# A change to a kernel

A Trainium2 kernel in raw Bass. Each change is traced through the code before it is run; then its result is given, and at the end why.

## The inputs

From the reference program:

~~~python
kernel_name = 'mk_adaln_ffn_d1_seqx_r2_8be9c0'
_drawn_inputs = setup_inputs
def setup_inputs(seed: int=0):
    np.random.seed(seed)
    _w = jnp.asarray
    def _rec_inputs():
        import jax
        import jax.numpy as jnp
        _rk = jax.random.key(seed)
        x = -7.109e-05 + 0.9999 * jax.random.normal(jax.random.fold_in(_rk, 1), (64, 128, 2048), jnp.float32)
        _lenS = 128 - jax.random.randint(jax.random.fold_in(_rk, 7), (64,), 0, max(1, 128 // 4) + 1, jnp.int32)
        _lenS2 = 128 - jax.random.randint(jax.random.fold_in(_rk, 8), (64,), 0, max(1, 128 // 4) + 1, jnp.int32)
        itok_B_0_15 = jax.random.randint(jax.random.fold_in(_rk, 11), (64,), 0, 16, jnp.int32)
        return (x, itok_B_0_15)
    x, itok_B_0_15 = _rec_inputs()
    def _L0_cond_setup():
        import jax, jax.numpy as jnp
        import numpy as np
        B, C, T = (64, 128, 2048)
        S, D = (16, 128)
        key = jax.random.key(seed)
        k1, k2, k3 = jax.random.split(key, 3)
        x = jax.random.normal(k1, (B, C, T), dtype=jnp.float32)
        condition = jax.random.randint(k2, (B,), 0, S, dtype=jnp.int64)
        bound = float(np.sqrt(6.0 / C))
        weights = jax.random.uniform(k3, (S, C, D), dtype=jnp.float32, minval=-bound, maxval=bound)
        return {'x': x, 'condition': condition, 'weights': weights}
    _L0_cond_all = _L0_cond_setup()
    _L0_cond_in = {k: v for k, v in _L0_cond_all.items() if k in ('weights',)}
    del _L0_cond_all
    def _L0_ffn_setup():
        import jax, jax.numpy as jnp
        import numpy as np
        K_TOP = 8
        key = jax.random.key(seed)
        k1, k2, k3 = jax.random.split(key, 3)
        B, S, H, E = (4, 2048, 2048, 64)
        hidden_states = jax.random.normal(k1, (B, S, H), dtype=jnp.float32)
        router_weight = jax.random.normal(k2, (E, H), dtype=jnp.float32)
        router_bias = jnp.zeros((E,), dtype=jnp.float32)
        expert_bias = jax.random.normal(k3, (E, H), dtype=jnp.float32) * 0.1
        return {'hidden_states': hidden_states, 'router_weight': router_weight, 'router_bias': router_bias, 'expert_bias': expert_bias}
    _L0_ffn_all = _L0_ffn_setup()
    _L0_ffn_in = {k: v for k, v in _L0_ffn_all.items() if k in ('router_weight', 'router_bias', 'expert_bias')}
    del _L0_ffn_all
    return {'x': x, 'itok_B_0_15': itok_B_0_15, 'L0_cond_weights': _L0_cond_in['weights'], 'L0_ffn_router_weight': _L0_ffn_in['router_weight'], 'L0_ffn_router_bias': _L0_ffn_in['router_bias'], 'L0_ffn_expert_bias': _L0_ffn_in['expert_bias']}
def setup_inputs(seed=0):
    import zlib
    import numpy as np
    out = dict(_drawn_inputs(seed))
    spreads = {'L0_ffn_router_bias': (0.0, 0.1)}
    factors = {}
    for name, (base, spread) in spreads.items():
        noise = np.random.default_rng([zlib.crc32(name.encode()), seed]).standard_normal(out[name].shape)
        drawn = base * np.exp(spread * noise) if base else spread * noise
        out[name] = jnp.asarray(drawn.astype(out[name].dtype))
    for name, factor in factors.items():
        out[name] = (out[name] * factor).astype(out[name].dtype)
    return out
~~~

## The kernel

This version passes the check below.

~~~python
from contextlib import ExitStack
import concourse.bass as bass
from concourse import mybir
F32 = mybir.dt.float32
F32R = mybir.dt.float32r
I32 = mybir.dt.int32
ALU = mybir.AluOpType
ACT = mybir.ActivationFunctionType
AX = mybir.AxisListType
P = 128
PIECE = 512
LOWEST = -3.0e38
XRING = 8
UNROLL = 4
TURNED = 1
def adaln_router(nc, x, condition, weights, router_weight, router_bias, expert_bias, out):
    B, C, T = x.shape
    S, _, D = weights.shape
    E = router_weight.shape[0]
    PIECES = T // PIECE
    SLOTS = 2 * PIECES
    BLOCKS = PIECE // P
    TB = T // P
    HALF = T // 2
    PH = PIECES // 2
    PLAIN = PIECES - 1
    RUN = P
    GROUPS = C // 32
    LOOPS = B // 2 // UNROLL - 1
    assert C == P and D == P and E == 64 and B % (2 * UNROLL) == 0 and PIECES == 4
    with ExitStack() as ctx:
        def sb(name, shape, dt=F32):
            return ctx.enter_context(nc.sbuf_tensor(name, shape, dt))
        def bank(name):
            return ctx.enter_context(nc.psum_tensor(name, [P, PIECE], F32))
        def sem(name):
            return ctx.enter_context(nc.semaphore(name))
        ident = sb("ident", [P, P])
        cond_sb = sb("cond_sb", [1, B], I32)
        bias_sb = sb("bias_sb", [P, E])
        router_hl = sb("router_hl", [P, TB, 2, E], F32R)
        expert_hl = sb("expert_hl", [P, T], F32R)
        w_all_hl = sb("w_all_hl", [P, 2, S, D], F32R)
        x_sb = sb("x_sb", [P, XRING, T])
        x_turn = sb("x_turn", [P, 2, 2, GROUPS, RUN])
        x_hi = sb("x_hi", [P, 2, T], F32R)
        x_lo = sb("x_lo", [P, 2, T], F32R)
        out_sb = sb("out_sb", [P, 2, T])
        w_sb = sb("w_sb", [P, 4, D])
        w_hl = sb("w_hl", [P, 8, 2, D], F32R)
        xt_hi = sb("xt_hi", [P, 2, BLOCKS, 2, P], F32R)
        xt_lo = sb("xt_lo", [P, 2, BLOCKS, 2, P], F32R)
        kept_t_hi = sb("kept_t_hi", [P, 2, 2, P], F32R)
        kept_t_lo = sb("kept_t_lo", [P, 2, 2, P], F32R)
        w_sum = sb("w_sum", [P, 2, 2])
        zt_sb = sb("zt_sb", [P, 2, P])
        z_sb = sb("z_sb", [P, 2, E])
        logits = sb("logits", [P, 2, E])
        rest = sb("rest", [P, 2, E])
        top8 = sb("top8", [P, 2, 8])
        neg_max = sb("neg_max", [P, 2])
        e_all = sb("e_all", [P, 2, E])
        e_rest = sb("e_rest", [P, 2, E])
        e_kept = sb("e_kept", [P, 2, E])
        sums = sb("sums", [P, 2, 2])
        inv_sums = sb("inv_sums", [P, 2, 2])
        kept_twice = sb("kept_twice", [P, 2, 2, E])
        w_all = out_sb[:, 0, :].rearrange("p (s d) -> p s d", s=S)
        expert_sb = out_sb[:, 1, :]
        router_sb = x_sb[0:E, XRING - 1, :]
        xt_ps = [bank(f"xt_ps{i}") for i in range(4)]
        p_ps = [bank(f"p_ps{i}") for i in range(2)]
        zt_ps = bank("zt_ps")
        scores_ps = bank("scores_ps")
        z_ps = scores_ps[:, 0:4 * E]
        logits_ps = scores_ps[:, 4 * E:6 * E]
        kept_t_ps = scores_ps[:, 0:2 * P]
        x_loaded = [sem(f"x_loaded{i}") for i in range(XRING)]
        first_half_loaded = [sem(f"first_half_loaded{i}") for i in range(2)]
        x_turn_loaded = [sem(f"x_turn_loaded{i}") for i in range(2)]
        out_stored = [sem(f"out_stored{i}") for i in range(2)]
        router_loaded = sem("router_loaded")
        w_loaded = sem("w_loaded")
        expert_loaded = sem("expert_loaded")
        bias_loaded = sem("bias_loaded")
        cond_loaded = sem("cond_loaded")
        ident_zero = sem("ident_zero")
        ident_ready = sem("ident_ready")
        router_in_ps = sem("router_in_ps")
        router_hi_ready = sem("router_hi_ready")
        router_ready = sem("router_ready")
        expert_hi_ready = sem("expert_hi_ready")
        expert_ready = sem("expert_ready")
        w_all_hi_ready = sem("w_all_hi_ready")
        w_all_ready = sem("w_all_ready")
        x_lo_ready = sem("x_lo_ready")
        xt_in_ps = sem("xt_in_ps")
        relaid_in_ps = sem("relaid_in_ps")
        xt_hi_ready = sem("xt_hi_ready")
        xt_lo_ready = sem("xt_lo_ready")
        p_ready = sem("p_ready")
        finished = sem("finished")
        routed = sem("routed")
        x_hi_ready = sem("x_hi_ready")
        w_hl_ready = sem("w_hl_ready")
        w_ready = sem("w_ready")
        zt_ready = sem("zt_ready")
        z_in_ps = sem("z_in_ps")
        z_ready = sem("z_ready")
        logits_in_ps = sem("logits_in_ps")
        logits_ready = sem("logits_ready")
        top8_ready = sem("top8_ready")
        rest_ready = sem("rest_ready")
        neg_max_ready = sem("neg_max_ready")
        exp_ready = sem("exp_ready")
        e_kept_ready = sem("e_kept_ready")
        inv_ready = sem("inv_ready")
        kept_ready = sem("kept_ready")
        w_sum_ready = sem("w_sum_ready")
        kept_t_in_ps = sem("kept_t_in_ps")
        kept_t_hi_ready = sem("kept_t_hi_ready")
        kept_t_ready = sem("kept_t_ready")
        def is_loop(m):
            return not isinstance(m, int)
        def wait(eng, s, value):
            if is_loop(value) or value > 0:
                eng.wait_ge(s, value)
        def steps(eng, step):
            for j in range(-UNROLL, 0):
                i = UNROLL + j
                step(0, j, True, i >= 1, i >= 2)
            with eng.Fori(0, LOOPS) as m:
                for j in range(UNROLL):
                    step(m, j, True, True, True)
            step(LOOPS, 0, False, True, True)
            step(LOOPS, 1, False, False, True)
        def first(m, o):
            return not is_loop(m) and 4 * m + o == 0
        def loads(m, o, r):
            return 16 * (m + (2 * o + r) // XRING + 1)
        block = ctx.enter_context(nc.Block())
        @block.sync
        def _(sp):
            def load(m, o, r):
                b = 8 * m + 2 * o + r
                wait(sp, finished, PIECES * (b - XRING + 1))
                place = (2 * o + r) % XRING
                sp.dma_start(x_sb[:, place, :], x[b, :, :]).then_inc(x_loaded[place], 16)
            def store(m, o, r):
                b = 8 * m + 2 * o + r
                for h in range(2):
                    sp.wait_ge(finished, PIECES * b + PH * (h + 1))
                    sp.dma_start(out[b, :, h * HALF:(h + 1) * HALF],
                                 out_sb[:, r, h * HALF:(h + 1) * HALF]).then_inc(out_stored[r], 16)
            x_pairs = x.rearrange("(i r) (g c) t -> i c (r g) t", r=2, c=32)
            def load_turned(m, o):
                i = 4 * m + o
                wait(sp, relaid_in_ps, 2 * (i - 1))
                for a in range(GROUPS):
                    t0 = TURNED * PIECE + a * RUN
                    sp.dma_start(x_turn[32 * a:32 * (a + 1), o % 2, :, :, :].rearrange("p r g s -> p (r g) s"),
                                 x_pairs[i, :, :, t0:t0 + RUN]).then_inc(x_turn_loaded[o % 2], 16)
            sp.dma_start(router_sb, router_weight).then_inc(router_loaded, 16)
            for h, landed in ((0, first_half_loaded), (1, x_loaded)):
                for r in range(2):
                    cols = slice(h * HALF, (h + 1) * HALF)
                    sp.dma_start(x_sb[:, r, cols], x[r, :, cols]).then_inc(landed[r], 16)
                if h == 0:
                    load_turned(0, 0)
            sp.dma_start(cond_sb[:, :], condition).then_inc(cond_loaded, 16)
            sp.dma_start(w_all, weights.rearrange("s c d -> c s d")).then_inc(w_loaded, 16)
            load(0, 1, 0)
            load(0, 1, 1)
            load_turned(0, 1)
            sp.dma_start(bias_sb[:, :], router_bias.to_broadcast([P, E])).then_inc(bias_loaded, 16)
            for r in range(2):
                sp.dma_start(expert_sb[r * E:(r + 1) * E, :], expert_bias).then_inc(expert_loaded, 16)
            load(0, 2, 0)
            load(0, 2, 1)
            load_turned(0, 2)
            sp.wait_ge(router_in_ps, 1)
            for r in range(2):
                load(0, 3, r)
                if r == 0:
                    load_turned(0, 3)
                store(0, 0, r)
            with sp.Fori(0, LOOPS) as m:
                for i in range(UNROLL, 2 * UNROLL):
                    for r in range(2):
                        load(m, i, r)
                        if r == 0:
                            load_turned(m, i)
                        store(m, i - 3, r)
            for o in range(1, UNROLL):
                for r in range(2):
                    store(LOOPS, o, r)
            for s in out_stored:
                sp.wait_ge(s, 16 * B)
        @block.tensor
        def _(pe):
            def transposes(m, o, v):
                r, n = v % 2, v // 2
                if n == TURNED:
                    return
                if first(m, o) and n == 0:
                    pe.wait_ge(first_half_loaded[r], 16)
                if n == (PH if first(m, o) else 0):
                    pe.wait_ge(x_loaded[(2 * o + r) % XRING], loads(m, o, r))
                wait(pe, xt_lo_ready, SLOTS * (4 * m + o) + v - 3)
                for q in range(BLOCKS):
                    c0 = n * PIECE + q * P
                    last = pe.transpose(xt_ps[v % 4][:, q * P:(q + 1) * P],
                                        x_sb[:, (2 * o + r) % XRING, c0:c0 + P], ident[:, :])
                last.then_inc(xt_in_ps, 1)
            def route(m, o, n):
                i = 4 * m + o
                if n == 0:
                    wait(pe, zt_ready, i)
                pe.wait_ge(xt_lo_ready, SLOTS * i + 2 * n + 2)
                for q in range(BLOCKS):
                    t = n * BLOCKS + q
                    for xt in (xt_hi, xt_lo):
                        last = pe.matmul(zt_ps[:, 0:2 * P],
                                         router_hl[:, t, :, :].rearrange("p a e -> p (a e)"),
                                         xt[:, n % 2, q, :, :].rearrange("p r c -> p (r c)"),
                                         start=(t == 0 and xt is xt_hi),
                                         stop=(t == TB - 1 and xt is xt_lo))
                last.then_inc(routed, 1)
            def turn_z(m, o):
                i = 4 * m + o
                wait(pe, kept_t_ready, i)
                wait(pe, logits_ready, i)
                pe.wait_ge(zt_ready, i + 1)
                for r in range(2):
                    last = pe.transpose(z_ps[:, r * 2 * E:(r + 1) * 2 * E], zt_sb[:, r, :], ident[:, :])
                last.then_inc(z_in_ps, 1)
            def score(m, o):
                i = 4 * m + o
                pe.wait_ge(w_ready, 2 * i + 2)
                pe.wait_ge(z_ready, i + 1)
                for r in range(2):
                    last = pe.matmul(logits_ps[:, r * E:(r + 1) * E], w_sb[:, (2 * o + r) % 4, :],
                                     z_sb[:, r, :], start=True, stop=True)
                last.then_inc(logits_in_ps, 1)
            def turn_kept(m, o):
                i = 4 * m + o
                pe.wait_ge(kept_ready, 2 * i + 2)
                for r in range(2):
                    last = pe.transpose(kept_t_ps[:, r * P:(r + 1) * P],
                                        kept_twice[:, r, :, :].rearrange("p a e -> p (a e)"), ident[:, :])
                last.then_inc(kept_t_in_ps, 1)
            def project(m, o, v):
                r, n = v // PIECES, v % PIECES
                b = 8 * m + 2 * o + r
                pe.wait_ge(x_lo_ready, PIECES * b + n + 1)
                wait(pe, finished, PIECES * b + n - 1)
                acc = p_ps[n % 2][:, :]
                cols = slice(n * PIECE, (n + 1) * PIECE)
                w = w_hl[:, (2 * o + r) % 8, :, :]
                if n == 0:
                    pe.wait_ge(w_hl_ready, b + 1)
                pe.matmul(acc, w[:, 0, :], x_hi[:, r, cols], start=True, stop=False)
                pe.matmul(acc, w[:, 0, :], x_lo[:, r, cols], start=False, stop=False)
                pe.matmul(acc, w[:, 1, :], x_hi[:, r, cols], start=False, stop=False)
                if v == 0:
                    pe.wait_ge(kept_t_ready, 4 * m + o + 1)
                pe.matmul(acc, kept_t_hi[:, o % 2, r, :], expert_hl[:, cols], start=False, stop=False)
                pe.matmul(acc, kept_t_lo[:, o % 2, r, :], expert_hl[:, cols],
                          start=False, stop=True).then_inc(p_ready, 1)
            pe.wait_ge(ident_ready, 1)
            pe.wait_ge(router_loaded, 16)
            for t in range(TB):
                q = t % (TB // 2)
                if t // BLOCKS == TURNED:
                    block_of_router = router_sb[:, TURNED * PIECE:(TURNED + 1) * PIECE].rearrange(
                        "e (k j) -> e j k", k=P)[:, t % BLOCKS, :]
                else:
                    block_of_router = router_sb[:, t * P:(t + 1) * P]
                last = pe.transpose(p_ps[t // (TB // 2)][:, q * E:(q + 1) * E], block_of_router, ident[0:E, 0:E])
            last.then_inc(router_in_ps, 1)
            def step(m, j, new, mid, old):
                i = UNROLL + j
                for v in range(SLOTS):
                    if new:
                        transposes(m, i, v)
                    if mid and v == 3:
                        score(m, i - 1)
                    if mid and v == 7:
                        turn_kept(m, i - 1)
                    if old:
                        if i == 2 and v == 0:
                            pe.wait_ge(expert_ready, 1)
                        project(m, i - 2, v)
                    if mid and v == 1:
                        turn_z(m, i - 1)
                    if mid and v == 0:
                        route(m, i - 1, PIECES - 1)
                    if new and v in ((2, 4, 6) if old else (3, 5, 7)):
                        if i == 0 and v == 3:
                            pe.wait_ge(router_ready, 2)
                        route(m, i, v // 2 - 1)
            steps(pe, step)
        @block.scalar
        def _(act):
            def xt_high(m, o, v):
                r, n = v % 2, v // 2
                i = 4 * m + o
                if n == TURNED:
                    act.wait_ge(relaid_in_ps, 2 * i + v - 2 * TURNED + 1)
                else:
                    act.wait_ge(xt_in_ps, 2 * PLAIN * i + (v if n < TURNED else v - 2) + 1)
                wait(act, routed, PIECES * i + n - 1)
                act.copy(xt_hi[:, n % 2, :, r, :],
                         xt_ps[v % 4][:, :].rearrange("p (q c) -> p q c", c=P)).then_inc(xt_hi_ready, 1)
            def x_high(m, o, r, h):
                b = 8 * m + 2 * o + r
                act.wait_ge(x_loaded[(2 * o + r) % XRING], loads(m, o, r))
                wait(act, p_ready, PIECES * (b - 1))
                cols = slice(h * HALF, (h + 1) * HALF)
                act.copy(x_hi[:, r, cols], x_sb[:, (2 * o + r) % XRING, cols]).then_inc(x_hi_ready, 1)
            def zt_copy(m, o):
                i = 4 * m + o
                act.wait_ge(routed, PIECES * (i + 1))
                act.copy(zt_sb[:, :, :], zt_ps[:, 0:2 * P].rearrange("p (r c) -> p r c", r=2)).then_inc(zt_ready, 1)
            def exponentials(m, o):
                i = 4 * m + o
                wait(act, inv_ready, i)
                act.wait_ge(neg_max_ready, i + 1)
                for r in range(2):
                    act.activation(e_all[:, r, :], logits[:, r, :], ACT.Exp, bias=neg_max[:, r:r + 1],
                                   accum_out=sums[:, 1, r:r + 1]).then_inc(exp_ready, 1)
                act.wait_ge(rest_ready, 2 * i + 2)
                for r in range(2):
                    act.activation(e_rest[:, r, :], rest[:, r, :], ACT.Exp,
                                   bias=neg_max[:, r:r + 1]).then_inc(exp_ready, 1)
            def kept_high(m, o):
                i = 4 * m + o
                wait(act, p_ready, SLOTS * (i - 1))
                act.wait_ge(kept_t_in_ps, i + 1)
                act.copy(kept_t_hi[:, o % 2, :, :],
                         kept_t_ps.rearrange("p (r c) -> p r c", r=2)).then_inc(kept_t_hi_ready, 1)
            def norm(m, o):
                i = 4 * m + o
                wait(act, kept_t_in_ps, i)
                act.wait_ge(inv_ready, i + 1)
                for r in range(2):
                    act.mul(kept_twice[:, r, :, :], e_kept[:, r, :].unsqueeze(1).to_broadcast([P, 2, E]),
                            inv_sums[:, 0, r:r + 1]).then_inc(kept_ready, 1)
                wait(act, finished, SLOTS * (i - 1))
                for r in range(2):
                    act.mul(w_sum[:, o % 2, r:r + 1], sums[:, 0, r:r + 1],
                            inv_sums[:, 1, r:r + 1]).then_inc(w_sum_ready, 1)
            act.wait_ge(router_in_ps, 1)
            for g in range(2):
                act.copy(router_hl[:, g * TB // 2:(g + 1) * TB // 2, 0, :],
                         p_ps[g][:, :].rearrange("p (t e) -> p t e", e=E)).then_inc(router_hi_ready, 1)
            def step(m, j, new, mid, old):
                i = UNROLL + j
                for v in range(SLOTS):
                    if i == 0 and v == 7:
                        act.wait_ge(w_loaded, 16)
                        act.copy(w_all_hl[:, 0, :, :], w_all).then_inc(w_all_hi_ready, 1)
                    if i == 1 and v == 4:
                        act.wait_ge(expert_loaded, 32)
                        act.copy(expert_hl[:, :], expert_sb).then_inc(expert_hi_ready, 1)
                    if mid and v == 1:
                        zt_copy(m, i - 1)
                    if new:
                        xt_high(m, i, v)
                    if mid and v == 6:
                        norm(m, i - 1)
                    if mid and v == 7:
                        kept_high(m, i - 1)
                    if old and v in (0, 2):
                        x_high(m, i - 2, 1, v // 2)
                    if mid and v in (5, 6):
                        x_high(m, i - 1, 0, v - 5)
                    if mid and v == 4:
                        exponentials(m, i - 1)
            steps(act, step)
        @block.vector
        def _(dve):
            def xt_low(m, o, v):
                r, n = v % 2, v // 2
                dve.wait_ge(xt_hi_ready, SLOTS * (4 * m + o) + v + 1)
                dve.tensor_tensor(xt_lo[:, n % 2, :, r, :], xt_ps[v % 4][:, :].rearrange("p (q c) -> p q c", c=P),
                                  xt_hi[:, n % 2, :, r, :].bitcast(F32), ALU.subtract).then_inc(xt_lo_ready, 1)
            def relay(m, o, v):
                r = v % 2
                i = 4 * m + o
                if v == 2 * TURNED:
                    dve.wait_ge(x_turn_loaded[o % 2], 16 * GROUPS * (2 * m + o // 2 + 1))
                wait(dve, xt_lo_ready, SLOTS * i + v - 3)
                dve.transpose(xt_ps[v % 4][:, :].rearrange("p (q g c) -> p q g c", g=GROUPS, c=32),
                              x_turn[:, o % 2, r, :, :].rearrange("p g (c q) -> p q g c", c=32)
                              ).then_inc(relaid_in_ps, 1)
            def z_sum(m, o):
                dve.wait_ge(z_in_ps, 4 * m + o + 1)
                dve.tensor_reduce(z_sb[:, :, :], z_ps.rearrange("p (r a e) -> p r e a", r=2, a=2),
                                  AX.X, ALU.add).then_inc(z_ready, 1)
            def add_bias(m, o):
                i = 4 * m + o
                dve.wait_ge(logits_in_ps, i + 1)
                wait(dve, exp_ready, 4 * i)
                dve.tensor_tensor(logits[:, :, :], logits_ps.rearrange("p (r e) -> p r e", r=2),
                                  bias_sb[:, :].unsqueeze(1).to_broadcast([P, 2, E]),
                                  ALU.add).then_inc(logits_ready, 1)
            def top(m, o):
                for r in range(2):
                    dve.max(top8[:, r, :], logits[:, r, :]).then_inc(top8_ready, 1)
                dve.wait_ge(top8_ready, 2 * (4 * m + o) + 2)
                dve.tensor_scalar(neg_max[:, :], top8[:, :, 0], -1.0, None,
                                  ALU.mult).then_inc(neg_max_ready, 1)
                for r in range(2):
                    dve.match_replace(rest[:, r, :], top8[:, r, :], logits[:, r, :],
                                      LOWEST).then_inc(rest_ready, 1)
            def keep(m, o):
                i = 4 * m + o
                dve.wait_ge(exp_ready, 4 * i + 4)
                for r in range(2):
                    dve.scalar_tensor_tensor(e_kept[:, r, :], e_all[:, r, :], 1.0, e_rest[:, r, :],
                                             ALU.mult, ALU.subtract,
                                             accum_out=sums[:, 0, r:r + 1]).then_inc(e_kept_ready, 1)
                dve.wait_ge(e_kept_ready, 2 * i + 2)
                dve.reciprocal(inv_sums[:, :, :], sums[:, :, :]).then_inc(inv_ready, 1)
            def kept_low(m, o):
                dve.wait_ge(kept_t_hi_ready, 4 * m + o + 1)
                dve.tensor_tensor(kept_t_lo[:, o % 2, :, :],
                                  kept_t_ps.rearrange("p (r c) -> p r c", r=2),
                                  kept_t_hi[:, o % 2, :, :].bitcast(F32), ALU.subtract).then_inc(kept_t_ready, 1)
            def finish(m, o, v):
                r, n = v // PIECES, v % PIECES
                cols = slice(n * PIECE, (n + 1) * PIECE)
                if v == 0:
                    dve.wait_ge(w_sum_ready, 2 * (4 * m + o) + 2)
                if n == 0:
                    wait(dve, out_stored[r], 32 * (4 * m + o))
                dve.wait_ge(p_ready, SLOTS * (4 * m + o) + v + 1)
                dve.scalar_tensor_tensor(out_sb[:, r, cols], p_ps[n % 2][:, :], w_sum[:, o % 2, r:r + 1],
                                         x_sb[:, (2 * o + r) % XRING, cols],
                                         ALU.mult, ALU.add).then_inc(finished, 1)
            for g in range(2):
                dve.wait_ge(router_hi_ready, g + 1)
                dve.tensor_tensor(router_hl[:, g * TB // 2:(g + 1) * TB // 2, 1, :],
                                  p_ps[g][:, :].rearrange("p (t e) -> p t e", e=E),
                                  router_hl[:, g * TB // 2:(g + 1) * TB // 2, 0, :].bitcast(F32),
                                  ALU.subtract).then_inc(router_ready, 1)
            def step(m, j, new, mid, old):
                i = UNROLL + j
                for v in range(SLOTS):
                    if i == 1 and v == 0:
                        dve.wait_ge(w_all_hi_ready, 1)
                        dve.tensor_tensor(w_all_hl[:, 1, :, :], w_all, w_all_hl[:, 0, :, :].bitcast(F32),
                                          ALU.subtract).then_inc(w_all_ready, 1)
                    if i == 1 and v == 5:
                        dve.wait_ge(expert_hi_ready, 1)
                        dve.tensor_tensor(expert_hl[E:2 * E, :], expert_sb[E:2 * E, :],
                                          expert_hl[E:2 * E, :].bitcast(F32),
                                          ALU.subtract).then_inc(expert_ready, 1)
                    if new:
                        xt_low(m, i, v)
                    if mid and v == 7:
                        kept_low(m, i - 1)
                    if mid and v == 2:
                        z_sum(m, i - 1)
                    if mid and v == 3:
                        if i == 1:
                            dve.wait_ge(bias_loaded, 16)
                        add_bias(m, i - 1)
                        dve.wait_ge(logits_ready, 4 * m + i)
                    if mid and v == 5:
                        keep(m, i - 1)
                    if old:
                        if i == 2 and v == 0:
                            dve.wait_ge(w_all_ready, 1)
                            dve.wait_ge(expert_ready, 1)
                        finish(m, i - 2, v)
                    if mid and v == 3:
                        top(m, i - 1)
                    if new and (v + 2) // 2 == TURNED:
                        relay(m, i, v + 2)
            steps(dve, step)
        @block.gpsimd
        def _(pool):
            pool.memset(ident[:, :], 0.0).then_inc(ident_zero, 1)
            pool.wait_ge(ident_zero, 1)
            pool.affine_select(out=ident[:, :], in_=ident[:, :], compare_op=ALU.not_equal, fill=1.0, base=0,
                               pattern=[[-1, P]], channel_multiplier=1).then_inc(ident_ready, 1)
            pool.wait_ge(cond_loaded, 16)
            pool.wait_ge(w_all_ready, 1)
            def pick_weights(m, o, r):
                b = 8 * m + 2 * o + r
                w = w_hl[:, (2 * o + r) % 8, :, :]
                wait(pool, p_ready, PIECES * (b - 7))
                s = pool.value_load(cond_sb[0:1, bass.ds(b, 1)], min_val=0, max_val=S - 1)
                pool.tensor_copy(w, w_all_hl[:, :, bass.ds(s, 1), :].rearrange("p h a d -> p h (a d)")
                                 .bitcast(F32)).then_inc(w_hl_ready, 1)
                pool.wait_ge(w_hl_ready, b + 1)
                wait(pool, logits_in_ps, 4 * m + o - 1)
                pool.tensor_tensor(w_sb[:, (2 * o + r) % 4, :], w[:, 0, :].bitcast(F32),
                                   w[:, 1, :].bitcast(F32), ALU.add).then_inc(w_ready, 1)
            def x_low(m, o, r):
                b = 8 * m + 2 * o + r
                for n in range(PIECES):
                    cols = slice(n * PIECE, (n + 1) * PIECE)
                    if n % PH == 0:
                        pool.wait_ge(x_hi_ready, 2 * b + n // PH + 1)
                    pool.tensor_tensor(x_lo[:, r, cols], x_sb[:, (2 * o + r) % XRING, cols],
                                       x_hi[:, r, cols].bitcast(F32), ALU.subtract).then_inc(x_lo_ready, 1)
            def step(m, j, new, mid, old):
                i = UNROLL + j
                if old:
                    x_low(m, i - 2, 1)
                if new:
                    for r in range(2):
                        pick_weights(m, i, r)
                if mid:
                    x_low(m, i - 1, 0)
            steps(pool, step)
_INS = ["x", "itok_B_0_15", "L0_cond_weights", "L0_ffn_router_weight", "L0_ffn_router_bias", "L0_ffn_expert_bias"]
def kernel(**inputs):
    import numpy as np
    import concourse.bacc as bacc
    from concourse.bass_utils import run_bass_kernel_spmd
    nc = bacc.Bacc("TRN2", target_bir_lowering=False, num_devices=1)
    arrays, aps = {}, []
    for name in _INS:
        a = np.ascontiguousarray(inputs[name])
        if a.ndim == 1:
            a = a.reshape(1, -1)
        arrays[name] = a
        aps.append(nc.dram_tensor(name, a.shape, mybir.dt.from_np(a.dtype), kind="ExternalInput").ap())
    shape = inputs["x"].shape
    aps.append(nc.dram_tensor("out", shape, F32, kind="ExternalOutput").ap())
    adaln_router(nc, *aps)
    r = run_bass_kernel_spmd(nc, [arrays], core_ids=[0])
    return r.results[0]["out"]
~~~

## The check

Each version is built for the chip and then run in the instruction-level simulator with its race detector on. The run must end, and the outputs must be finite and agree with the reference within bounds. A version can fail by a data race, a semaphore race, a deadlock, NaN or inf, wrong values, a read of memory that it has not written, or a refusal by the build. The simulator fills memory that was never written with NaN and refuses most reads of bytes that still belong to an earlier tile.

## Change 1, to the kernel above

~~~diff
--- before.py
+++ after.py
@@ -12,7 +12,8 @@
 LOWEST = -3.0e38
 XRING = 8
 UNROLL = 4
-TURNED = 1
+EARLY = 2
+TURNED = 3
 def adaln_router(nc, x, condition, weights, router_weight, router_bias, expert_bias, out):
     B, C, T = x.shape
     S, _, D = weights.shape
@@ -40,7 +41,7 @@
         bias_sb = sb("bias_sb", [P, E])
         router_hl = sb("router_hl", [P, TB, 2, E], F32R)
         expert_hl = sb("expert_hl", [P, T], F32R)
-        w_all_hl = sb("w_all_hl", [P, 2, S, D], F32R)
+        w_all = sb("w_all", [P, S, D])
         x_sb = sb("x_sb", [P, XRING, T])
         x_turn = sb("x_turn", [P, 2, 2, GROUPS, RUN])
         x_hi = sb("x_hi", [P, 2, T], F32R)
@@ -65,7 +66,6 @@
         sums = sb("sums", [P, 2, 2])
         inv_sums = sb("inv_sums", [P, 2, 2])
         kept_twice = sb("kept_twice", [P, 2, 2, E])
-        w_all = out_sb[:, 0, :].rearrange("p (s d) -> p s d", s=S)
         expert_sb = out_sb[:, 1, :]
         router_sb = x_sb[0:E, XRING - 1, :]
         xt_ps = [bank(f"xt_ps{i}") for i in range(4)]
@@ -79,6 +79,7 @@
         first_half_loaded = [sem(f"first_half_loaded{i}") for i in range(2)]
         x_turn_loaded = [sem(f"x_turn_loaded{i}") for i in range(2)]
         out_stored = [sem(f"out_stored{i}") for i in range(2)]
+        last_stored = sem("last_stored")
         router_loaded = sem("router_loaded")
         w_loaded = sem("w_loaded")
         expert_loaded = sem("expert_loaded")
@@ -91,8 +92,7 @@
         router_ready = sem("router_ready")
         expert_hi_ready = sem("expert_hi_ready")
         expert_ready = sem("expert_ready")
-        w_all_hi_ready = sem("w_all_hi_ready")
-        w_all_ready = sem("w_all_ready")
+        w_hi_ready = sem("w_hi_ready")
         x_lo_ready = sem("x_lo_ready")
         xt_in_ps = sem("xt_in_ps")
         relaid_in_ps = sem("relaid_in_ps")
@@ -136,6 +136,8 @@
             step(LOOPS, 1, False, False, True)
         def first(m, o):
             return not is_loop(m) and 4 * m + o == 0
+        def early(m, o):
+            return not is_loop(m) and 4 * m + o < EARLY
         def loads(m, o, r):
             return 16 * (m + (2 * o + r) // XRING + 1)
         block = ctx.enter_context(nc.Block())
@@ -155,7 +157,7 @@
             x_pairs = x.rearrange("(i r) (g c) t -> i c (r g) t", r=2, c=32)
             def load_turned(m, o):
                 i = 4 * m + o
-                wait(sp, relaid_in_ps, 2 * (i - 1))
+                wait(sp, relaid_in_ps, 2 * (i - EARLY - 1))
                 for a in range(GROUPS):
                     t0 = TURNED * PIECE + a * RUN
                     sp.dma_start(x_turn[32 * a:32 * (a + 1), o % 2, :, :, :].rearrange("p r g s -> p (r g) s"),
@@ -165,13 +167,10 @@
                 for r in range(2):
                     cols = slice(h * HALF, (h + 1) * HALF)
                     sp.dma_start(x_sb[:, r, cols], x[r, :, cols]).then_inc(landed[r], 16)
-                if h == 0:
-                    load_turned(0, 0)
-            sp.dma_start(cond_sb[:, :], condition).then_inc(cond_loaded, 16)
-            sp.dma_start(w_all, weights.rearrange("s c d -> c s d")).then_inc(w_loaded, 16)
             load(0, 1, 0)
             load(0, 1, 1)
-            load_turned(0, 1)
+            sp.dma_start(cond_sb[:, :], condition).then_inc(cond_loaded, 16)
+            sp.dma_start(w_all[:, :, :], weights.rearrange("s c d -> c s d")).then_inc(w_loaded, 16)
             sp.dma_start(bias_sb[:, :], router_bias.to_broadcast([P, E])).then_inc(bias_loaded, 16)
             for r in range(2):
                 sp.dma_start(expert_sb[r * E:(r + 1) * E, :], expert_bias).then_inc(expert_loaded, 16)
@@ -193,14 +192,20 @@
                         store(m, i - 3, r)
             for o in range(1, UNROLL):
                 for r in range(2):
-                    store(LOOPS, o, r)
-            for s in out_stored:
-                sp.wait_ge(s, 16 * B)
+                    if (o, r) != (UNROLL - 1, 1):
+                        store(LOOPS, o, r)
+            for n in range(PIECES):
+                cols = slice(n * PIECE, (n + 1) * PIECE)
+                sp.wait_ge(finished, PIECES * (B - 1) + n + 1)
+                sp.dma_start(out[B - 1, :, cols], out_sb[:, 1, cols]).then_inc(last_stored, 16)
+            sp.wait_ge(last_stored, 16 * PIECES)
+            for r in range(2):
+                sp.wait_ge(out_stored[r], 16 * (B - 2 * r))
         @block.tensor
         def _(pe):
             def transposes(m, o, v):
                 r, n = v % 2, v // 2
-                if n == TURNED:
+                if n == TURNED and not early(m, o):
                     return
                 if first(m, o) and n == 0:
                     pe.wait_ge(first_half_loaded[r], 16)
@@ -209,8 +214,11 @@
                 wait(pe, xt_lo_ready, SLOTS * (4 * m + o) + v - 3)
                 for q in range(BLOCKS):
                     c0 = n * PIECE + q * P
-                    last = pe.transpose(xt_ps[v % 4][:, q * P:(q + 1) * P],
-                                        x_sb[:, (2 * o + r) % XRING, c0:c0 + P], ident[:, :])
+                    block_of_x = x_sb[:, (2 * o + r) % XRING, c0:c0 + P]
+                    if n == TURNED:
+                        block_of_x = x_sb[:, (2 * o + r) % XRING, n * PIECE:(n + 1) * PIECE].rearrange(
+                            "c (k j) -> c j k", k=P)[:, q, :]
+                    last = pe.transpose(xt_ps[v % 4][:, q * P:(q + 1) * P], block_of_x, ident[:, :])
                 last.then_inc(xt_in_ps, 1)
             def route(m, o, n):
                 i = 4 * m + o
@@ -281,11 +289,16 @@
             def step(m, j, new, mid, old):
                 i = UNROLL + j
                 for v in range(SLOTS):
-                    if new:
+                    if new and i == 2 and v < 4:
+                        if v == 0:
+                            for ahead in range(4):
+                                transposes(m, i, ahead)
+                            turn_kept(m, 0)
+                    elif new:
                         transposes(m, i, v)
                     if mid and v == 3:
                         score(m, i - 1)
-                    if mid and v == 7:
+                    if mid and v == 7 and i != 1:
                         turn_kept(m, i - 1)
                     if old:
                         if i == 2 and v == 0:
@@ -305,10 +318,12 @@
             def xt_high(m, o, v):
                 r, n = v % 2, v // 2
                 i = 4 * m + o
-                if n == TURNED:
-                    act.wait_ge(relaid_in_ps, 2 * i + v - 2 * TURNED + 1)
+                if early(m, o):
+                    act.wait_ge(xt_in_ps, SLOTS * i + v + 1)
+                elif n == TURNED:
+                    act.wait_ge(relaid_in_ps, 2 * (i - EARLY) + v - 2 * TURNED + 1)
                 else:
-                    act.wait_ge(xt_in_ps, 2 * PLAIN * i + (v if n < TURNED else v - 2) + 1)
+                    act.wait_ge(xt_in_ps, 2 * EARLY + 2 * PLAIN * i + (v if n < TURNED else v - 2) + 1)
                 wait(act, routed, PIECES * i + n - 1)
                 act.copy(xt_hi[:, n % 2, :, r, :],
                          xt_ps[v % 4][:, :].rearrange("p (q c) -> p q c", c=P)).then_inc(xt_hi_ready, 1)
@@ -357,10 +372,7 @@
             def step(m, j, new, mid, old):
                 i = UNROLL + j
                 for v in range(SLOTS):
-                    if i == 0 and v == 7:
-                        act.wait_ge(w_loaded, 16)
-                        act.copy(w_all_hl[:, 0, :, :], w_all).then_inc(w_all_hi_ready, 1)
-                    if i == 1 and v == 4:
+                    if i == 1 and v == 5:
                         act.wait_ge(expert_loaded, 32)
                         act.copy(expert_hl[:, :], expert_sb).then_inc(expert_hi_ready, 1)
                     if mid and v == 1:
@@ -389,7 +401,7 @@
                 r = v % 2
                 i = 4 * m + o
                 if v == 2 * TURNED:
-                    dve.wait_ge(x_turn_loaded[o % 2], 16 * GROUPS * (2 * m + o // 2 + 1))
+                    dve.wait_ge(x_turn_loaded[o % 2], 16 * GROUPS * (2 * m + o // 2))
                 wait(dve, xt_lo_ready, SLOTS * i + v - 3)
                 dve.transpose(xt_ps[v % 4][:, :].rearrange("p (q g c) -> p q g c", g=GROUPS, c=32),
                               x_turn[:, o % 2, r, :, :].rearrange("p g (c q) -> p q g c", c=32)
@@ -448,15 +460,6 @@
             def step(m, j, new, mid, old):
                 i = UNROLL + j
                 for v in range(SLOTS):
-                    if i == 1 and v == 0:
-                        dve.wait_ge(w_all_hi_ready, 1)
-                        dve.tensor_tensor(w_all_hl[:, 1, :, :], w_all, w_all_hl[:, 0, :, :].bitcast(F32),
-                                          ALU.subtract).then_inc(w_all_ready, 1)
-                    if i == 1 and v == 5:
-                        dve.wait_ge(expert_hi_ready, 1)
-                        dve.tensor_tensor(expert_hl[E:2 * E, :], expert_sb[E:2 * E, :],
-                                          expert_hl[E:2 * E, :].bitcast(F32),
-                                          ALU.subtract).then_inc(expert_ready, 1)
                     if new:
                         xt_low(m, i, v)
                     if mid and v == 7:
@@ -472,12 +475,11 @@
                         keep(m, i - 1)
                     if old:
                         if i == 2 and v == 0:
-                            dve.wait_ge(w_all_ready, 1)
                             dve.wait_ge(expert_ready, 1)
                         finish(m, i - 2, v)
                     if mid and v == 3:
                         top(m, i - 1)
-                    if new and (v + 2) // 2 == TURNED:
+                    if new and (v + 2) // 2 == TURNED and not early(m, i):
                         relay(m, i, v + 2)
             steps(dve, step)
         @block.gpsimd
@@ -487,18 +489,24 @@
             pool.affine_select(out=ident[:, :], in_=ident[:, :], compare_op=ALU.not_equal, fill=1.0, base=0,
                                pattern=[[-1, P]], channel_multiplier=1).then_inc(ident_ready, 1)
             pool.wait_ge(cond_loaded, 16)
-            pool.wait_ge(w_all_ready, 1)
+            pool.wait_ge(w_loaded, 16)
             def pick_weights(m, o, r):
                 b = 8 * m + 2 * o + r
                 w = w_hl[:, (2 * o + r) % 8, :, :]
+                full = w_sb[:, (2 * o + r) % 4, :]
+                s = pool.value_load(cond_sb[0:1, bass.ds(b, 1)], min_val=0, max_val=S - 1)
+                wait(pool, logits_in_ps, 4 * m + o - 1)
+                pool.tensor_copy(full, w_all[:, bass.ds(s, 1), :].rearrange("p a d -> p (a d)")).then_inc(w_ready, 1)
                 wait(pool, p_ready, PIECES * (b - 7))
-                s = pool.value_load(cond_sb[0:1, bass.ds(b, 1)], min_val=0, max_val=S - 1)
-                pool.tensor_copy(w, w_all_hl[:, :, bass.ds(s, 1), :].rearrange("p h a d -> p h (a d)")
-                                 .bitcast(F32)).then_inc(w_hl_ready, 1)
-                pool.wait_ge(w_hl_ready, b + 1)
-                wait(pool, logits_in_ps, 4 * m + o - 1)
-                pool.tensor_tensor(w_sb[:, (2 * o + r) % 4, :], w[:, 0, :].bitcast(F32),
-                                   w[:, 1, :].bitcast(F32), ALU.add).then_inc(w_ready, 1)
+                pool.wait_ge(w_ready, b + 1)
+                pool.tensor_copy(w[:, 0, :], full).then_inc(w_hi_ready, 1)
+                pool.wait_ge(w_hi_ready, b + 1)
+                pool.tensor_tensor(w[:, 1, :], full, w[:, 0, :].bitcast(F32),
+                                   ALU.subtract).then_inc(w_hl_ready, 1)
+            def expert_low():
+                pool.wait_ge(expert_hi_ready, 1)
+                pool.tensor_tensor(expert_hl[E:2 * E, :], expert_sb[E:2 * E, :],
+                                   expert_hl[E:2 * E, :].bitcast(F32), ALU.subtract).then_inc(expert_ready, 1)
             def x_low(m, o, r):
                 b = 8 * m + 2 * o + r
                 for n in range(PIECES):
@@ -514,6 +522,8 @@
                 if new:
                     for r in range(2):
                         pick_weights(m, i, r)
+                if i == 1:
+                    expert_low()
                 if mid:
                     x_low(m, i - 1, 0)
             steps(pool, step)
~~~

### Trace

1. The hunks, in order.
- Constants: `EARLY = 2`, `TURNED` goes from 1 to 3.
- `w_all_hl` (16 KiB per partition) is removed; `w_all` becomes its own 8 KiB tile instead of a view of `out_sb[:, 0]`.
- Semaphores: `last_stored` and `w_hi_ready` are added; `w_all_hi_ready` and `w_all_ready` are removed. `early()` is added.
- SP: the `load_turned` wait becomes `2*(i-3)`; turned loads 0 and 1 are dropped; the prologue is reordered; the last sample is stored in four pieces.
- PE: pairs 0 and 1 transpose piece 3 themselves from a strided view; at `i == 2` four transposes are issued ahead and `turn_kept(m, 0)` follows them.
- ACT: new `xt_high` counts; the `w_all` split is gone; the expert copy moves to `v == 5`.
- DVE: new `relay` count, relay skipped for early pairs; the weight and expert low parts are removed.
- Pool: `pick_weights` splits per sample; `expert_low` is added at `i == 1`.

2. Scope of `i == 1` and `i == 2`. In `steps`, the prologue gives `i` = 0..3, the loop 4..7, the tail 4 and 5. These branches run only in the prologue with `m = 0`.

3. `xt_in_ps`. Pairs 0 and 1 increment 8 each; later pairs increment 6. Before pair i ≥ 2 the total is 16 + 6(i−2) = 4 + 6i, which equals `2*EARLY + 2*PLAIN*i`. With `TURNED = 3`, v = 0..5 uses `v`, so pair 2 waits for 17..22. The counts agree.

4. `relaid_in_ps`. Relay runs at v = 4, 5 for slots 6, 7, two increments per pair from pair 2 on. ACT waits `2*(i-2) + v - 6 + 1`: pair 2 needs 1, 2; pair 31 needs 59, 60. SP's `load_turned(i)` overwrites the slot read by relay(i−2), whose total is 2(i−3), as written. For i = 2, 3 the values are −2 and 0 and the wait is skipped. In the loop i ≥ 4, so the value is at least 2.

5. `x_turn_loaded`. Slot 0 is first loaded for pair 2: m = 0, o = 2 waits 64·1. Pair 3 waits 64 on slot 1. Pair 4 (m = 0, o = 4) waits 128; pair 8 (m = 1, o = 4) waits 256, its fourth load. A later load on the slot is issued only after the relay that consumed the earlier count.

6. Relay banks. Slot 6 writes `xt_ps[2]`, guarded by `xt_lo_ready >= 8i + 3`, met after xt_low(2). Slot 7 writes `xt_ps[3]` after 8i + 4. The next pair's PE transposes at v = 2, 3 wait 8(i+1) − 1 and 8(i+1), which are xt_low(6) and xt_low(7). Both banks are ordered.

7. Is the strided layout consistent? The relay gives output partition 32a + j from `x_turn[..., s = 4j + q]`, token 128a + 4j + q = 4k + q of the piece, with k = 32a + j. The early PE view `"c (k j) -> c j k", k=P` at `[:, q, :]` gives token 4k + q, and the router block uses the same rearrangement under `t // BLOCKS == TURNED`. The operand keeps dim 0 as partition with a free step of 4 fp32 elements, the form of `block_of_router`. For pair 0, piece 3 follows the `x_loaded` wait at `n == PH`.

8. Does deferring `turn_kept(0)` deadlock? ACT's `kept_high(0)` at step 1, v = 7 waits `kept_t_in_ps >= 1`, after `xt_high(1, 7)`. PE at step 2, v = 0 issues transposes(2, 0..3), waiting `xt_lo_ready` 13, 14, 15, 16. Value 16 comes from xt_low(1, 7), which DVE issues before `kept_low(0)`. It needs `xt_high(1, 7)`, which needs `routed >= 6`; route(1, 0) and route(1, 1) run at step 1, v = 3, 5, giving 5 and 6. `x_loaded` for samples 4, 5 has no blocking wait. `turn_kept(0)` needs `norm(0)` from ACT v = 6. No cycle forms.

9. ACT's step 1 before that point. At v = 5 the expert copy needs only `expert_loaded`. `x_high(0, 0, r=0)` waits p_ready at a negative value and is skipped. `project(0, v=0)` follows `turn_kept(0)` and gets `kept_t_ready` from kept_low(0).

10. `scores_ps` with the later `turn_kept(0)`. It writes columns 0:256, read earlier by z_sum(0); `kept_ready` descends from score(0), which waited `z_ready`. `turn_z(1)` at step 2, v = 1 waits `kept_t_ready >= 1`. score(1) at v = 3 follows turn_z(1) and `z_ready >= 2`. The bank has one user at a time.

11. Pool's new chain. `full` slot (2o+r)%4 is reread by score(i−2), guarded by `logits_in_ps >= i − 1`. `w_ready >= b+1` orders the copy before the read of `full`; `w_hi_ready >= b+1` orders the high part before the subtract. `w_hl` slot reuse waits `p_ready >= 4(b−7)`. `w_all` is covered by `w_loaded >= 16`.

12. Is the rewrite of `full` ordered after Pool's own earlier reads? The subtract of sample b−4 reads `full` slot b%4; the copy for sample b overwrites it. In the passing code Pool only wrote `w_sb`. No wait names that subtract directly: Pool no longer waits on `w_hl_ready`. PE waits `w_hl_ready >= b−3` in project of pair i−2, during step i. At Pool step i, `x_low(i−2, 1)` waits `x_hi_ready` for sample 2i−3; that `x_high` waits `p_ready >= 4(2i−4)`, samples up to 2i−5 only. So project of samples 2i−4, 2i−3 is not covered there. `logits_in_ps >= i−1` is score(i−2) at PE step i−1, before that project. No semaphore chain covers it.

13. What remains is same-engine order. Between the subtract of b−4 and the copy of b, Pool waits on `w_ready` and `w_hi_ready` for later instructions of its own queue. The Trainium skill, GPSIMD Engine Reference, states that each core works on its own 16 partitions and takes instructions in turn; both accesses are partition-local. Completion of the later copy for b−1, waited on through `w_hi_ready >= b`, means every core has passed the earlier subtract. The suspicion closes on that wait.

14. `expert_low`. It reads `expert_hl` after `expert_hi_ready`, and writes in place on partitions 64:128 with both inputs starting alike. It runs after pick_weights(1) and before `x_low(0, 0)`; ACT's copy depends on nothing from later Pool work. `expert_sb` is `out_sb[:, 1]`; `finish` keeps `dve.wait_ge(expert_ready, 1)` before overwriting. The removed `w_all_ready` wait guarded an alias that is gone.

15. Float32r outputs from Pool. `tensor_copy(w[:, 0, :], full)` converts F32 to F32R; high plus low sums to `full` by construction. `x_low` already writes an F32R output on this engine.

16. Tail stores. `out_stored[0]` gets 32 samples × 32 = 1024 = 16·64. `out_stored[1]` gets 31 × 32 = 992 = 16·62. `last_stored` waits 64, the full count; `finished` 253..256 are reached. `finish(31)` waits 32·31 = 992 on both. SBUF shrinks by 8 KiB.

17. Weighing. Counts, banks and the deferred `turn_kept(0)` all close. The riskiest new access is the overwrite of `full` after Pool's own read, closed by `pool.wait_ge(w_hi_ready, b + 1)` of the preceding sample; a race report there is the residual risk. The forecast is a pass.

Verdict before the run: it passes the check (chance of passing: 70 in 100).

### Result

The version failed with a data race.

~~~text
RaceCondition: Serialization hazard (Pool instruction with Q7 core 4 reading SBUF partitions 64-79 then Pool instruction with Q7 core 0 reading SBUF partitions 64-79): the earlier instruction is Pool instruction #19 and engine Pool is only synchronized with Pool instructions through #18 when the current instruction issues; two Q7 cores both reading, or both writing, the same 16 SBUF partitions at the same time can corrupt data and hang the Pool engine (seen on trn2 hardware). Make the Pool engine wait for the earlier instruction's completion before it issues the current one.
Earlier instruction:
I-3199 :  PL TensorTensor wait:S[w_hi_ready]>=4 out=[dt.float32r@w_hl_set+896:[[2048, 128], [1, 128]]] in=[dt.float32@w_sb_set+384:[[512, 128], [1, 128]], dt.float32@w_hl_set+768:[[2048, 128], [1, 128]]] op=AluOpType.subtract  update:S[w_hl_ready]++1
Current instruction:
I-3201 :  PL TensorTensor wait:S[expert_hi_ready]>=1 out=[dt.float32r@expert_hl_set+131072:[[2048, 64], [1, 2048]]] in=[dt.float32@out_sb_set+264192:[[4096, 64], [1, 2048]], dt.float32@expert_hl_set+131072:[[2048, 64], [1, 2048]]] op=AluOpType.subtract  update:S[expert_ready]++1
~~~

## Trying a fix

The message pairs two Pool subtracts. The earlier, #19, is the last one in pick_weights(0, 1, 1), sample 3: it waits w_hi_ready >= 4 and reads 128 partitions, so Q7 core 4 reads 64-79. The current one is the change's new expert_low: its operands start at partition 64, so core 0 reads 64-79. Pool's last own wait, w_hi_ready >= 4, covers only #18, and expert_hi_ready comes from ACT. A repair must wait for #19: it is the fourth increment of w_hl_ready. The same slip stands behind expert_low: x_low(0, 0) uses 128 partitions and waits only for x_hi_ready, so its core 4 can meet expert_low's core 0. That side needs expert_ready >= 1. Waits around the subtract keep it on Pool.

~~~diff
--- before.py
+++ after.py
@@ -505,7 +505,9 @@
                                    ALU.subtract).then_inc(w_hl_ready, 1)
             def expert_low():
+                pool.wait_ge(w_hl_ready, 4)
                 pool.wait_ge(expert_hi_ready, 1)
                 pool.tensor_tensor(expert_hl[E:2 * E, :], expert_sb[E:2 * E, :],
                                    expert_hl[E:2 * E, :].bitcast(F32), ALU.subtract).then_inc(expert_ready, 1)
+                pool.wait_ge(expert_ready, 1)
             def x_low(m, o, r):
                 b = 8 * m + 2 * o + r
~~~

Samples 0 to 3 have raised w_hl_ready four times before expert_low, so the first wait is met and covers #19. The second covers expert_low before any later full-width Pool instruction. Neither can deadlock: both counts come from Pool instructions already issued, and ACT's expert copy precedes the x_high that x_low(0, 0) awaits. Every other printed Pool tensor instruction starts at partition 0. The rounding of Pool's copy into float32r, or a later hidden race, is the remaining risk; a pass is likely. Chance of passing: 86 in 100.

The patched version passed the check.

The run confirms that the two waits together let the check pass; the second, `pool.wait_ge(expert_ready, 1)`, was not tested alone, and the patched version was not run on a chip. The patch cures the fault with completion waits on both sides of `expert_low`. It gives up the overlap of that subtract with its two Pool neighbours and leaves every part of the change in place.

## Why change 1 failed

The message supplies the deciding rule: two Q7 cores must not both read, or both write, the same 16 partitions at the same time, even in different tensors. The cores are counted from the operand's start partition. Before the change this subtract ran on DVE, outside the Q7 cores. The Trainium skill, GPSIMD Engine Reference, agrees that consecutive Pool instructions are no barrier between cores; on a chip, whether the two meet depends on timing.

The trace in hindsight. Step 14 visited the place: "It runs after pick_weights(1) and before `x_low(0, 0)`" is true of issue order, but not of completion. It named both neighbours and checked data dependences, operand starts and deadlock, but never asked which wait orders `expert_low` after the completion of the subtract before it, or `x_low(0, 0)` after the completion of `expert_low`.

The print showed two signs. The slice `[E:2 * E, :]` makes this the only Pool tensor instruction that starts above partition 0. The last instruction of `pick_weights` raises `w_hl_ready`, and in the failing version no Pool wait names that semaphore.

Step 12's "No semaphore chain covers it" is false: the wait that step 13 names, `w_hi_ready >= b`, is met by a Pool instruction later than the subtract of sample b−4, and the message counts such a wait as covering everything "through" that instruction. Step 13's premise, "each core works on its own 16 partitions", holds for the accesses it judged, which start at partition 0. It does not carry over to `expert_low` as a fixed map: core k handles partitions 16k to 16k+15 only when the operand starts at 0.

Step 17 ranked the wrong access. The overwrite of `full` that it named also stands in the patched version, from sample 8 on without a direct wait on `w_hl_ready` (the added wait for 4 covers samples 4 to 7), and was not reported there. The semaphore counts of steps 3 to 5 recount correctly.

To carry over. When two Pool instructions have operands that start at different partitions, check whether different Q7 cores both read, or both write, the same 16 partitions. Where they do, Pool needs a wait or an explicit drain for the completion of the earlier one, or a wait for that of a Pool tensor instruction issued between the two, before it issues the later one, even where they share no tensor.
